# A change to a kernel

A Trainium2 kernel in raw Bass. Each change is traced through the code before it is run; then its result is given, and at the end why.

## The inputs

From the reference program:

~~~python
kernel_name = 'mk_gnn_preln_d4_gnn_r32_642b5a'
~~~

The reference program's inputs, by name, type and shape:

~~~text
x: float32 [3125, 128]
src: int32 [53125]
dst: int32 [53125]
edge_attr_128: float32 [53125, 128]
L0_gnn_W1: float32 [256, 128]
L0_gnn_b1: float32 [128]
L0_gnn_W2: float32 [128, 128]
L0_gnn_b2: float32 [128]
L1_gnn_u: float32 [32, 128]
L1_gnn_W1: float32 [256, 128]
L1_gnn_b1: float32 [128]
L1_gnn_W2: float32 [128, 128]
L1_gnn_b2: float32 [128]
L2_gnn_W1: float32 [128, 64]
L2_gnn_b1: float32 [64]
L2_gnn_W2: float32 [64, 128]
L2_gnn_b2: float32 [128]
L3_gnn_msg_w1: float32 [384, 128]
L3_gnn_msg_b1: float32 [128]
L3_gnn_msg_w2: float32 [128, 128]
L3_gnn_msg_b2: float32 [128]
L3_gnn_upd_w1: float32 [256, 128]
L3_gnn_upd_b1: float32 [128]
L3_gnn_upd_w2: float32 [128, 128]
L3_gnn_upd_b2: float32 [128]
~~~

## The kernel

This version passes the check below. Parts that the changes do not touch are left out, as marked.

~~~python
import numpy as np
import concourse.bass as bass
from concourse import mybir
from contextlib import ExitStack, contextmanager
F32 = mybir.dt.float32
I32 = mybir.dt.int32
BF16 = mybir.dt.bfloat16
F16 = mybir.dt.float16
U8 = mybir.dt.uint8
BYTES = {F32: 4, I32: 4, BF16: 2, F16: 2, U8: 1}
ALU = mybir.AluOpType
ACT = mybir.ActivationFunctionType
AX = mybir.AxisListType
P = 128
N, E, D, H2 = 3125, 53125, 128, 64
NB = -(-N // P)
NP = NB * P
NLAST = N - (NB - 1) * P
EC = -(-E // P)
EP = EC * P
ELAST = E - (EC - 1) * P
ET = -(-EC // P)
NK = NB + 1
G = 2
SLOT = G * P
SLOTS = (E + NB * (SLOT - 1)) // SLOT
BUF = 8
SLOTS = -(-SLOTS // BUF) * BUF
ST = -(-SLOTS // P)
RW = D + 2
# ... lines 31 to 36 stand in the diff
KC = 4
W = 24
PAIRS = EC // 2
HW = NB * W
HBLOCKS = 16
WS = BANK // HBLOCKS
LIMIT = 254.0
FAST, GENERAL = 0, 1
ROWB = 4
HOTB = 4
class Signal:
    path = None
# ... lines 49 to 52 left out
        if Signal.path not in self.on_path:
            self.on_path[Signal.path] = self.make()
        return self.on_path[Signal.path]
    def at(self, n):
        return self.base.get(Signal.path, 0) + n
    def passed(self, n):
        self.base[Signal.path] = self.at(n)
@contextmanager
def path(which):
    Signal.path = which
    yield
    Signal.path = None
class Space:
    def __init__(self, flat, dt):
        self.flat, self.unit, self.used = flat, BYTES[dt], 0
    def again(self):
        self.used = 0
    def take(self, shape, dt=F32):
        size = -(-int(np.prod(shape[1:])) * BYTES[dt] // 4) * 4
        first, self.used = self.used, self.used + size
# ... lines 73 to 81 left out
def banks():
    return [(k, BANK * k, min(BANK, NP - BANK * k)) for k in range(BANKS)]
def build(nc, x, src, dst, ea, l0, l1, l2, l3, out):
    ctx = ExitStack()
    with ctx:
        nc_ctx = ctx.enter_context(nc.allow_non_contiguous_dma(reason="small tables and bias columns"))
        def sb(name, shape, dt=F32):
            return ctx.enter_context(nc.sbuf_tensor(name, shape, dt))
        made_signals = [0]
        def signal(name):
            def make():
                made_signals[0] += 1
                return ctx.enter_context(nc.semaphore(f"{name}_{made_signals[0]}"))
            return Signal(make)
        def on(register):
            def wrap(f):
                @register
                def _(eng):
                    if Signal.path is None:
                        f(eng)
                    else:
                        with eng.If(eng.value_load(flags[0:1, Signal.path:Signal.path + 1], min_val=0, max_val=1)):
                            f(eng)
            return wrap
        def dram(name, shape, dt=F32):
            return nc.dram_tensor(name, shape, dt, kind="Internal").ap()
        rows_by_src = dram("rows_by_src", (EP, RW))
        rows_by_dst = dram("rows_by_dst", (EP, RW))
        tab_i_dram = [dram(f"tab_i{k}", (2, ST * P), I32) for k in range(2)]
# ... lines 111 to 117 stand in the diff
        n_nm = sb("n_nm", [P, NB, D])
        n_flat = n_nm[:, :, :].rearrange("p b f -> p (b f)")
        hid_t = n_flat
        by_dst = sb("by_dst", [P, 2, NP])
        agg_dst, cnt_bc = by_dst[:, 0, :], by_dst[:, 1, :]
        agg_sum = sb("agg_sum", [P, NP])
        dinv_bc = sb("dinv_bc", [P, NP])
# ... lines 125 to 129 left out
        between = sb("between", [P, NB, NP], U8)
# ... lines 131 to 135 left out
        iota = sb("iota", [P, P])
        iota_b = sb("iota_b", [P, P], BF16)
        iota_w = sb("iota_w", [P, HW], F16)
        part = sb("part", [P, 1])
        slot_id = sb("slot_id", [P, ST])
        place = sb("place", [P, G])
        ident = sb("ident", [P, P])
# ... lines 143 to 150 left out
        w2_g = sb("w2_g", [H2, D])
        w_msg = sb("w_msg", [P, 3, D])
        w2_msg = sb("w2_msg", [P, D])
        w_upd = sb("w_upd", [P, 2, D])
        w2_upd = sb("w2_upd", [P, D])
        b_cols = sb("b_cols", [P, 4])
        b_rows = sb("b_rows", [1, 6, D])
        b1_row = sb("b1_row", [1, H2])
        tab_row = sb("tab_row", [1, 2, 2, ST * P], I32)
        tab_bc = sb("tab_bc", [P, 2, 2, ST * P])
        shift = sb("shift", [P, 2, SLOTS, G])
# ... lines 162 to 167 stand in the diff
        pair_i = grid_space.take([P, EC, 2], I32)
# ... lines 169 to 174 stand in the diff
        lo_i = space.take([P, EC], I32)
        lo_f = space.take([P, EC])
        buck = space.take([P, EC])
        hot = space.take([P, NK, EC], BF16)
        ranks = space.take([P, EC])
        picked = space.take([P, EC])
        pos = space.take([P, EC])
        cnt = space.take([P, NK])
        tot = space.take([P, NK])
        first = space.take([P, NK])
        offs = space.take([P, NK])
        need_i = space.take([P, NB], I32)
        need = space.take([P, NB])
        ends = space.take([P, NB])
        slack = space.take([P, NB])
        passed = space.take([P, ST, NB])
        past = space.take([P, ST, NB])
        blk = space.take([P, ST])
        start = space.take([P, ST])
        tab_i = space.take([P, 2, ST], I32)
        tab_f = space.take([P, 2, ST])
# ... lines 196 to 204 stand in the diff
        lo_s = rows_space.take([P, EC])
        key_w = rows_space.take([P, EC])
        wide_hot = hots_space.take([P, 2 * HOTB, HW], BF16)
        low_hot = hots_space.take([P, 2 * HOTB, P], BF16)
        win_hot = hots_space.take([P, 2 * HOTB, W])
        acc = ctx.enter_context(nc.psum_tensor("acc", [P, 8 * BANK], F32))
        loaded = signal("loaded")
# ... lines 212 to 222 left out
        cleared = signal("cleared")
# ... lines 224 to 227 left out
        with nc.Block() as block:
            @on(block.sync)
            def _(sp):
                def load(to, of):
                    sp.dma_start(to, of).then_inc(loaded.h, 16)
# ... lines 233 to 251 left out
            def _(pool):
                pool.iota(iota_i[:, :], [[1, P]], base=0, channel_multiplier=0)
                pool.iota(wide_i[:, :], [[1, HW]], base=0, channel_multiplier=0)
                pool.iota(part_i[:, :], [[1, 1]], base=0, channel_multiplier=1)
                pool.iota(slot_i[:, :], [[P, ST]], base=0, channel_multiplier=1)
                pool.iota(place_i[:, :], [[1, G]], base=0, channel_multiplier=G).then_inc(iotas.h, 1)
            @on(block.vector)
            def _(dve):
                dve.memset(x_nm[:, NB - 1, :], 0.0).then_inc(vec.h, 1)
                dve.memset(idx_i[:, :, full:full + P], NP).then_inc(vec.h, 1)
# ... lines 262 to 265 left out
                dve.tensor_copy(iota[:, :], iota_i[:, :]).then_inc(vec.h, 1)
                dve.tensor_copy(iota_b[:, :], iota_i[:, :])
                dve.tensor_copy(iota_w[:, :], wide_i[:, :])
                dve.tensor_copy(part[:, :], part_i[:, :]).then_inc(vec.h, 1)
# ... lines 270 to 277 left out
        with nc.Block() as block:
            @on(block.vector)
            def _(dve):
                dve.tensor_copy(idx_f[:, :, :], idx_i[:, :, :]).then_inc(vec.h, 1)
                for k in range(2):
                    dve.wait_ge(turned_in.h, turned_in.at(k + 1))
                    dve.tensor_copy(keys[:, k, :], acc[:, BANK * k:BANK * k + EC])
                    dve.tensor_copy(pair_i[:, :, k], acc[:, BANK * k:BANK * k + EC])
            @on(block.tensor)
            def _(pe):
                pe.wait_ge(vec.h, vec.at(1))
                for k in range(2):
                    for t in range(ET):
                        w = min(P, EC - t * P)
                        last = pe.transpose(acc[:, BANK * k + t * P:BANK * k + t * P + w], idx_f[0:w, k, t * P:t * P + P], ident[0:w, 0:w])
# ... lines 293 to 295 left out
        def order(which):
            with nc.Block() as block:
                @on(block.vector)
                def _(dve):
# ... lines 300 to 309 left out
                    for b in range(NK):
                        ins = dve.tensor_scalar(hot[:, b, :], buck[:, :], float(b), 0.0, ALU.is_equal, ALU.add,
                                                accum_out=cnt[:, b:b + 1])
                    n[0] += 1
                    ins.then_inc(vec.h, 1)
# ... lines 315 to 350 left out
                def _(pe):
                    pe.wait_ge(cnt_ready.h, cnt_ready.at(1))
                    pe.matmul(acc[:, 0:NK], lower[:, :], cnt[:, :], start=True, stop=True)
                    pe.matmul(acc[:, BANK:BANK + NK], ones[:, 0:P], cnt[:, :], start=True, stop=True).then_inc(sums.h, 1)
                @on(block.sync)
                def _(sp):
# ... lines 357 to 361 left out
                    sp.dma_start(tab_bc[:, which, :, :], tab_f_dram[which].partition_broadcast(P)).then_inc(tabs_in.h, 16)
# ... lines 363 to 369 left out
        with nc.Block() as block:
            @on(block.vector)
            def _(dve):
                n = [0]
                def step(ins):
                    n[0] += 1
                    ins.then_inc(vec.h, 1)
                    dve.wait_ge(vec.h, vec.at(n[0]))
                dve.memset(low_bound[:, :], -LIMIT)
                step(dve.tensor_scalar(win_f[:, :], keys[0:1, 1, :].rearrange("p (m j) -> p m j", j=2)[:, :, 0:1].rearrange("p m a -> p (m a)"),
                                       float(NP - W), None, ALU.min))
                dve.tensor_copy(win_i[:, :], win_f[:, :])
# ... lines 382 to 391 stand in the diff
                dve.memset(between[:, 16:NB, :].rearrange("p b n -> p (b n)").bitcast(F32), 0.0)
            @on(block.gpsimd)
            def _(pool):
                pool.wait_ge(vec.h, vec.at(7))
                pool.memset(between[:, 0:16, :].rearrange("p b n -> p (b n)").bitcast(F32), 0.0)
            @on(block.tensor)
            def _(pe):
                pe.wait_ge(vec.h, vec.at(1))
                pe.matmul(acc[:, 0:PAIRS], ones[0:1, 0:P], win_f[:, :], start=True, stop=True).then_inc(sums.h, 1)
# ... lines 401 to 411 left out
        PG = KC // 2
        def scatter_rows(which, rows_out, with_windows):
# ... lines 414 to 418 left out
            with nc.Block() as block:
                @on(block.sync)
                def _(sp):
                    def body(it, fresh, ends_here):
                        for q in range(ROWB):
# ... lines 424 to 434 left out
                            if ends_here and q == ROWB - 1:
                                sp.dma_start(srow[:, q, 0:KC - 1, 0:D],
                                             ea[e:e + (KC - 1) * P, :].rearrange("(c p) f -> p c f", p=P)).then_inc(row_in[q].h, 16)
                                sp.dma_start(srow[0:ELAST, q, KC - 1, 0:D], ea[(EC - 1) * P:E, :]).then_inc(row_in[q].h, 16)
                            else:
                                sp.dma_start(srow[:, q, :, 0:D],
                                             ea[bass.ds(e, KC * P), :].rearrange("(c p) f -> p c f", p=P)).then_inc(row_in[q].h, 16)
# ... lines 442 to 445 left out
                def _(pool):
                    def body(it, fresh, ends_here):
                        for q in range(ROWB):
                            pool.wait_ge(staged.h, staged.at(q + 1) + it * ROWB)
                            pool.wait_ge(row_in[q].h, row_in[q].at(16 + 16 * (ends_here and q == ROWB - 1)) + it * 16)
                            pool.sem_inc(cleared.h, 1)
# ... lines 452 to 455 left out
                def is_first(it, i):
                    return isinstance(it, int) and it == 0 and i < 0
                @on(block.vector)
                def _(dve):
                    def collect(it, i):
                        first = dve.value_load(win_i[0:1, bass.ds(it * (ROWB * PG) + i, 1)], min_val=0, max_val=NP - W)
# ... lines 462 to 470 left out
                    def body(it, fresh, ends_here):
                        for q in range(ROWB):
# ... lines 473 to 479 left out
                            for i in range(q * PG, q * PG + PG):
                                if not is_first(it, i - HOTB):
                                    dve.wait_ge(pair_done.h, pair_done.at(i + 1 - HOTB) + it * (ROWB * PG))
                                for j in range(2):
# ... lines 484 to 486 left out
                                    ins = dve.tensor_scalar(win_hot[:, h, :], iota[:, 0:W], place_w[:, at], None, ALU.is_equal)
# ... lines 488 to 529 left out
        rows = rows_space.take([P, BUF, G, RW])
        onehot = hots_space.take([P, BUF * G, P])
# ... lines 532 to 535 left out
        slot_in = [signal(f"slot_in{q}") for q in range(BUF)]
        hot_ready = signal("hot_ready")
# ... lines 538 to 541 left out
        MLOOPS = SLOTS // MB
# ... lines 543 to 549 left out
        def column(eng, which, slot):
            return eng.value_load(tab_row[0:1, which, 1, bass.ds(slot, 1)], min_val=0, max_val=NP - P)
        def first_row(eng, which, slot):
            return eng.value_load(tab_row[0:1, which, 0, bass.ds(slot, 1)], min_val=0, max_val=E - SLOT)
        def sum_edges(which, rows_in, keep, to, on_act=None):
# ... lines 555 to 593 left out
                    def _(act):
                        on_act(act)
# ... lines 596 to 633 left out
            def _(pe):
                pe.wait_ge(vec.h, vec.at(1))
                pe.matmul(acc[0:1, 0:3], ones[:, 0:1], odd[:, :], start=True, stop=True).then_inc(sums.h, 1)
# ... lines 637 to 689 left out
        first_mm = signal("first_mm")
        hidden = signal("hidden")
        second_mm = signal("second_mm")
        added = signal("added")
# ... lines 694 to 731 left out
        def dense(parts, bias, w2, row, rows_in, to_x=True):
# ... lines 733 to 753 left out
                def _(act):
                    for k, c, w in banks():
                        act.wait_ge(first_mm.h, first_mm.at(k + 1))
                        act.activation(hid_t[:, c:c + w], acc[:, BANK * (k % 2):BANK * (k % 2) + w], ACT.Relu, bias=bias)\
                           .then_inc(hidden.h, 1)
# ... lines 759 to 769 left out
            def _(pool):
                pool.tensor_tensor(agg_sum[:, :], agg_sum[:, :], agg_dst, ALU.add)
            @on(block.vector)
            def _(dve):
                dve.tensor_scalar(h_t[:, :], cnt_bc, 1.0, None, ALU.add).then_inc(vec.h, 1)
                dve.wait_ge(rooted.h, rooted.at(1))
                dve.reciprocal(dinv_bc[:, :], hid_t).then_inc(vec.h, 1)
                dve.wait_ge(sums.h, sums.at(1))
                dve.tensor_copy(dinv_nm[:, :], acc[:, 0:NB])
            @on(block.scalar)
            def _(act):
                act.wait_ge(vec.h, vec.at(1))
                act.activation(hid_t, h_t[:, :], ACT.Sqrt).then_inc(rooted.h, 1)
            @on(block.tensor)
            def _(pe):
                pe.wait_ge(vec.h, vec.at(2))
                for b in range(NB):
                    last = pe.matmul(acc[:, b:b + 1], dinv_bc[0:1, b * P:b * P + P], ones[0:1, 0:1], start=True, stop=True)
                last.then_inc(sums.h, 1)
# ... lines 789 to 796 left out
        table_out = signal("table_out")
        gathered = [signal(f"gathered{q}") for q in range(BUF)]
        idx_ready = signal("idx_ready")
# ... lines 800 to 805 left out
        parted = signal("parted")
# ... lines 807 to 812 left out
        def store_table(sp, table, tile):
            sp.dma_start(table.rearrange("(b p) f -> p b f", p=P), tile).then_inc(table_out.h, 16)
            sp.wait_ge(table_out.h, table_out.at(16))
        slot_onehot, idxq, got = flight_buffers()
# ... lines 817 to 865 left out
        def spread():
# ... lines 867 to 875 left out
            with path(FAST):
                with nc.Block() as block:
# ... lines 878 to 915 left out
                    def _(pe):
                        pe.wait_ge(parted.h, parted.at(4))
                        def body(it, fresh, blocks=UB):
                            for u in range(blocks):
# ... lines 920 to 923 left out
                                for b in range(NB):
                                    last = pe.matmul(acc[:, u * BANK:u * BANK + 3 * H2], exact[:, u % 2, b, :], z_parts[:, b, :],
# ... lines 926 to 934 left out
            with path(GENERAL):
                with nc.Block() as block:
                    @on(block.sync)
                    def _(sp):
                        store_table(sp, z_table, z_nm)
                table_out.passed(16)
                gather_z(z_table)
                with nc.Block() as block:
                    @on(block.vector)
                    def _(dve):
                        for k, c, w in banks():
                            ins = dve.tensor_copy(agg_sum[0:H2, c:c + w], acc[0:H2, c:c + w])
# ... lines 947 to 950 left out
                    def _(pe):
                        pe.wait_ge(first_mm.h, first_mm.at(1))
                        for b in range(NB):
                            last = pe.transpose(acc[:, b * H2:b * H2 + H2], agg_sum[0:H2, b * P:b * P + P], ident[0:H2, 0:H2])
                        last.then_inc(turned_out.h, 1)
                first_mm.passed(1)
                turned_out.passed(1)
        with nc.Block() as block:
            @on(block.vector)
            def _(dve):
                for k, c, w in banks():
                    dve.tensor_tensor(h_t[:, c:c + w], h_t[:, c:c + w], dinv_bc[:, c:c + w], ALU.mult).then_inc(added.h, 1)
                dve.wait_ge(first_mm.h, first_mm.at(1))
                dve.tensor_copy(z_nm, acc[:, 0:NB * H2].rearrange("p (b f) -> p b f", f=H2))
            @on(block.tensor)
            def _(pe):
                for k, c, w in banks():
                    pe.wait_ge(added.h, added.at(k + 1))
                    for b in range(4 * k, 4 * k + w // P):
                        last = pe.matmul(acc[:, b * H2:b * H2 + H2], h_t[:, b * P:b * P + P], w1_g[:, :], start=True, stop=True)
# ... lines 971 to 974 left out
        with nc.Block() as block:
            @on(block.tensor)
            def _(pe):
                pe.matmul(acc[:, 0:H2], ones[0:1, 0:P], b1_row[:, :], start=True, stop=True).then_inc(first_mm.h, 1)
            @on(block.vector)
            def _(dve):
                dve.tensor_tensor(y_nm, y_nm, z_nm, ALU.add).then_inc(vec.h, 1)
                dve.wait_ge(vec.h, vec.at(1))
                dve.tensor_tensor(y_nm, y_nm, dinv_z, ALU.mult).then_inc(vec.h, 1)
                dve.wait_ge(vec.h, vec.at(2))
                dve.wait_ge(first_mm.h, first_mm.at(1))
# ... lines 986 to 992 left out
        with nc.Block() as block:
            @on(block.vector)
            def _(dve):
                dve.tensor_tensor(y_nm, y_nm, z_nm, ALU.add).then_inc(vec.h, 1)
                dve.wait_ge(vec.h, vec.at(1))
                dve.tensor_tensor(y_nm, y_nm, dinv_z, ALU.mult).then_inc(vec.h, 1)
                for k, c, w in banks():
                    dve.wait_ge(second_mm.h, second_mm.at(k + 1))
# ... lines 1001 to 1003 left out
            def _(pe):
                pe.wait_ge(vec.h, vec.at(2))
                for k, c, w in banks():
                    for b in range(w // P):
                        last = pe.transpose(acc[0:H2, c + b * P:c + b * P + P], y_nm[:, 4 * k + b, :], ident[:, :])
                    last.then_inc(turned_out.h, 1)
                for k, c, w in banks():
                    pe.wait_ge(hidden.h, hidden.at(k + 1))
                    pe.matmul(acc[:, c:c + w], ones[0:1, 0:P], b_rows[0:1, 2:3, :].broadcast_to([1, w // P, D]), start=True, stop=False)
                    for b in range(w // P):
                        last = pe.matmul(acc[:, c + b * P:c + b * P + P], h_t[0:H2, c + b * P:c + b * P + P], w2_g[:, :],
                                         start=False, stop=b == w // P - 1)
                    last.then_inc(second_mm.h, 1)
            @on(block.scalar)
            def _(act):
                for k, c, w in banks():
                    act.wait_ge(turned_out.h, turned_out.at(k + 1))
                    act.activation(h_t[0:H2, c:c + w], acc[0:H2, c:c + w], ACT.Copy).then_inc(hidden.h, 1)
# ... lines 1022 to 1026 left out
        q_nm = agg_dst.rearrange("p (b f) -> p b f", f=D)
        with nc.Block() as block:
            @on(block.tensor)
            def _(pe):
                for k, c, w in banks():
                    for b in range(w // P):
                        last = pe.matmul(acc[:, c + b * P:c + b * P + P], h_t[:, c + b * P:c + b * P + P], w_msg[:, 0, :], start=True, stop=True)
                    last.then_inc(first_mm.h, 1)
                for k, c, w in banks():
                    pe.wait_ge(added.h, added.at(k + 1))
                    pe.matmul(acc[:, c:c + w], ones[0:1, 0:P], b_rows[0:1, 4:5, :].broadcast_to([1, w // P, D]), start=True, stop=False)
                    for b in range(w // P):
                        last = pe.matmul(acc[:, c + b * P:c + b * P + P], h_t[:, c + b * P:c + b * P + P], w_msg[:, 1, :],
                                         start=False, stop=b == w // P - 1)
                    last.then_inc(second_mm.h, 1)
            @on(block.vector)
            def _(dve):
                for k, c, w in banks():
                    dve.wait_ge(first_mm.h, first_mm.at(k + 1))
                    dve.tensor_copy(p_nm[:, :, :].rearrange("p b f -> p (b f)")[:, c:c + w], acc[:, c:c + w]).then_inc(added.h, 1)
            @on(block.scalar)
# ... lines 1048 to 1072 stand in the diff
        plus = signal("plus")
# ... lines 1074 to 1264 stand in the diff
            sum_messages(False)
        with nc.Block() as block:
            @on(block.vector)
            def _(dve):
                dve.tensor_scalar(dinv_bc[0:1, :], cnt_bc[0:1, :], 1.0, None, ALU.min).then_inc(vec.h, 1)
                for k, c, w in banks():
                    dve.tensor_scalar(hid_t[:, c:c + w], cnt_bc[:, c:c + w], 1.0, None, ALU.max).then_inc(vec.h, 1)
# ... lines 1272 to 1274 left out
                    dve.tensor_tensor(hid_t[:, c:c + w], agg_sum[:, c:c + w], hid_t[:, c:c + w], ALU.mult).then_inc(first_mm.h, 1)
            @on(block.tensor)
            def _(pe):
                for k, c, w in banks():
                    pe.wait_ge(first_mm.h, first_mm.at(k + 1))
                    pe.matmul(acc[:, c:c + w], w2_msg[:, :], hid_t[:, c:c + w], start=True, stop=False)
                    pe.matmul(acc[:, c:c + w], b_rows[0:1, 5, :], dinv_bc[0:1, c:c + w], start=False, stop=True).then_inc(second_mm.h, 1)
            @on(block.scalar)
            def _(act):
                for k, c, w in banks():
                    act.wait_ge(second_mm.h, second_mm.at(k + 1))
                    act.activation(agg_dst[:, c:c + w], acc[:, c:c + w], ACT.Copy)
# ... lines 1287 to 1293 left out
            def _(sp):
                sp.dma_start(out[0:(NB - 1) * P, :].rearrange("(b p) f -> p b f", p=P), x_nm[:, 0:NB - 1, :]).then_inc(out_done.h, 16)
                sp.dma_start(out[(NB - 1) * P:N, :], x_nm[0:NLAST, NB - 1, :]).then_inc(out_done.h, 16)
                sp.wait_ge(out_done.h, out_done.at(32))
# ... lines 1298 to 1315 left out
~~~

## The check

Each version is built for the chip and then run in the instruction-level simulator with its race detector on. The run must end, and the outputs must be finite and agree with the reference within bounds. A version can fail by a data race, a semaphore race, a deadlock, NaN or inf, wrong values, a read of memory that it has not written, or a refusal by the build. The simulator fills memory that was never written with NaN and refuses most reads of bytes that still belong to an earlier tile. The race detector takes semaphore waits and drains, with what follows from them, as order. Queue order serves between TensorE's matmuls and transposes, except in the row-tile case below; on another engine it does not order a compute instruction's write after an earlier compute instruction's read, whatever the distance. It also counts as data races, when nothing orders them, two engines on one PSUM bank and 32-partition quadrant, reads included; two matmuls from different row tiles of one tiling mode into one bank and quadrant; and two Pool instructions in which different Q7 cores both read or both write the same 16 partitions, the cores being counted from each operand's start partition. A wait on an engine's compute instruction covers its earlier compute instructions. Most reads of SBUF or PSUM bytes last written under another tensor's name are refused, padding included.

## Change 1, to the kernel above

~~~diff
--- before.py
+++ after.py
@@ -31,6 +31,9 @@
 BANK = 512
 BANKS = -(-NP // BANK)
 MB = 4
+FL = 8
+MR = 4
+DG = 4
 UB = 6
 MASKED = 4096.0
 EPS = 1e-5
@@ -111,7 +114,7 @@
         tab_f_dram = [dram(f"tab_f{k}", (2, ST * P)) for k in range(2)]
         z_table = dram("z_table", (NP, H2))
         p_table = dram("p_table", (NP, D))
-        q_table = dram("q_table", (NP, D))
+        q_table = dram("q_table", (NP * 3, D), BF16)
         cnt_dram = dram("cnt_dram", (NP,))
         x_nm = sb("x_nm", [P, NB, D])
         h_t = sb("h_t", [P, NP])
@@ -162,6 +165,9 @@
         win_f = sb("win_f", [1, PAIRS])
         win_i = sb("win_i", [1, PAIRS], I32)
         place_w = sb("place_w", [P, EC])
+        win_nodes = sb("win_nodes", [3 * W, PAIRS])
+        in_win = sb("in_win", [3 * W, 1])
+        in_win_i = sb("in_win_i", [3 * W, 1], I32)
         src_g = sb("src_g", [P, EC], I32)
         grid_space = Space(dinv_bc[:, :], F32)
         keys = grid_space.take([P, 2, EC])
@@ -169,6 +175,9 @@
         pos_i = grid_space.take([P, 2, EC], I32)
         posq = sb("posq", [P, ROWB, KC], I32)
         space = Space(between[:, :, :].rearrange("p b n -> p (b n)"), U8)
+        rel = space.take([P, SLOTS * G])
+        src_i = space.take([P, SLOTS * G], I32)
+        slot_space = Space(space.flat[:, space.used:NB * NP], U8)
         idx_i = space.take([P, 2, ET * P], I32)
         idx_f = space.take([P, 2, ET * P])
         buck_i = space.take([P, EC], I32)
@@ -196,9 +205,6 @@
         hot_lo = space.take([P, 4, P], BF16)
         wide_i = space.take([P, HW], I32)
         cnt_nm = space.take([P, NB])
-        rel = space.take([P, SLOTS * G])
-        src_i = space.take([P, SLOTS * G], I32)
-        slot_space = Space(space.flat[:, space.used:NB * NP], U8)
         rows_space = Space(h_t[:, :], F32)
         hots_space = Space(n_flat, F32)
         srow = rows_space.take([P, ROWB, KC, RW])
@@ -382,10 +388,14 @@
                 dve.wait_ge(sums.h, sums.at(1))
                 step(dve.tensor_tensor(place_w[:, :].rearrange("p (m j) -> p m j", j=2), keys[:, 1, :].rearrange("p (m j) -> p m j", j=2),
                                        acc[:, 0:PAIRS].rearrange("p (m a) -> p m a", a=1).broadcast_to([P, PAIRS, 2]), ALU.subtract))
+                dve.tensor_scalar(in_win_i[:, :], part[0:3 * W, :], 43.0, None, ALU.mult)
                 step(dve.tensor_scalar(picked[:, :], place_w[:, :], 0.0, 0.0, ALU.is_lt, ALU.add, accum_out=odd[:, 0:1]))
+                dve.tensor_scalar(in_win_i[:, :], in_win_i[:, :], 7, None, ALU.logical_shift_right)
                 step(dve.tensor_scalar(picked[:, :], place_w[:, :], float(W), 0.0, ALU.is_ge, ALU.add, accum_out=odd[:, 1:2]))
                 step(dve.scalar_tensor_tensor(lo_s[:, :], buck[:, :], -float(P), keys[:, 0, :], ALU.mult, ALU.add))
+                dve.tensor_copy(in_win[:, :], in_win_i[:, :])
                 step(dve.scalar_tensor_tensor(key_w[:, :], buck[:, :], float(W), place_w[:, :], ALU.mult, ALU.add))
+                dve.tensor_scalar(win_nodes[:, :], acc[0:3 * W, 0:PAIRS], in_win[:, :], None, ALU.add)
                 step(dve.tensor_scalar(src_g[:, :], keys[:, 0, :], float(NP - 1), None, ALU.min))
                 ins = dve.memset(by_dst[:, :, :], 0.0)
                 ins.then_inc(vec.h, 1)
@@ -1048,25 +1058,61 @@
             def _(act):
                 for k, c, w in banks():
                     act.wait_ge(second_mm.h, second_mm.at(k + 1))
-                    act.activation(agg_dst[:, c:c + w], acc[:, c:c + w], ACT.Copy).then_inc(hidden.h, 1)
+                    act.activation(agg_dst[:, c:c + w], acc[:, c:c + w], ACT.Copy)
             @on(block.sync)
             def _(sp):
                 sp.wait_ge(added.h, added.at(BANKS))
                 store_table(sp, p_table, p_nm[:, :, :])
-                sp.wait_ge(hidden.h, hidden.at(BANKS))
-                sp.dma_start(q_table.rearrange("(b p) f -> p b f", p=P), q_nm).then_inc(table_out.h, 16)
-                sp.wait_ge(table_out.h, table_out.at(32))
-        for s, k in ((first_mm, BANKS), (added, BANKS), (second_mm, BANKS), (hidden, BANKS), (table_out, 32)):
+        for s, k in ((first_mm, BANKS), (added, BANKS), (second_mm, BANKS), (table_out, 16)):
             s.passed(k)
+        with path(FAST):
+            slot_space.again()
+            q_parts = slot_space.take([P, NB, 3, D], BF16)
+            def part_of(k, c, w):
+                return q_parts[:, c // D:(c + w) // D, k, :]
+            def by_block(flat, c, w):
+                return flat[:, c:c + w].rearrange("p (b f) -> p b f", f=D)
+            with nc.Block() as block:
+                @on(block.scalar)
+                def _(act):
+                    for k, c, w in banks():
+                        act.activation(part_of(0, c, w), by_block(agg_dst, c, w), ACT.Copy).then_inc(first_mm.h, 1)
+                    for k, c, w in banks():
+                        act.wait_ge(added.h, added.at(k + 1))
+                        act.activation(part_of(1, c, w), by_block(n_flat, c, w), ACT.Copy).then_inc(second_mm.h, 1)
+                @on(block.vector)
+                def _(dve):
+                    dve.memset(agg_sum[:, :], 0.0)
+                    for k, c, w in banks():
+                        dve.wait_ge(first_mm.h, first_mm.at(k + 1))
+                        dve.tensor_tensor(by_block(n_flat, c, w), by_block(agg_dst, c, w), part_of(0, c, w), ALU.subtract).then_inc(added.h, 1)
+                    for k, c, w in banks():
+                        dve.wait_ge(second_mm.h, second_mm.at(k + 1))
+                        dve.tensor_tensor(part_of(2, c, w), by_block(n_flat, c, w), part_of(1, c, w), ALU.subtract).then_inc(hidden.h, 1)
+                @on(block.sync)
+                def _(sp):
+                    sp.wait_ge(second_mm.h, second_mm.at(BANKS))
+                    sp.wait_ge(hidden.h, hidden.at(BANKS))
+                    store_table(sp, q_table.rearrange("(n k) f -> n (k f)", k=3), q_parts[:, :, :, :].rearrange("p b k f -> p b (k f)"))
+            for s in (first_mm, second_mm, hidden, added):
+                s.passed(BANKS)
+            table_out.passed(16)
+        with path(GENERAL):
+            with nc.Block() as block:
+                @on(block.vector)
+                def _(dve):
+                    dve.memset(agg_sum[:, :], 0.0)
         slot_space.again()
-        onehot = slot_space.take([P, MB * G, P])
-        idxq = slot_space.take([P, MB, G], I32)
-        got = slot_space.take([P, MB * G, D])
-        rows = slot_space.take([P, MB, G, D])
-        turned = slot_space.take([P, 2, 2 * P])
-        msg = slot_space.take([P, 2, D])
-        relued = slot_space.take([P, 2, D])
-        q_win = slot_space.take([W, MB, D])
+        onehot = slot_space.take([P, FL * G, P])
+        idxq = slot_space.take([P, FL, G], I32)
+        got = slot_space.take([P, FL, G * D])
+        rows = slot_space.take([P, FL, G, D])
+        turned = slot_space.take([P, 2, 2 * G * P])
+        msg = slot_space.take([P, MR, G * D])
+        relued = slot_space.take([P, MR, G, D])
+        q_win = slot_space.take([3 * W, FL, D], BF16)
+        win_turned = slot_space.take([3 * W, FL, SLOT], BF16)
+        dst_of = slot_space.take([3 * W, 2, DG * SLOT], I32)
         turn = signal("turn")
         turn_out = signal("turn_out")
         made = signal("made")
@@ -1074,191 +1120,178 @@
         cut = signal("cut")
         collected = signal("collected")
         summed = signal("summed")
-        win_in = [signal(f"win_in{q}") for q in range(MB)]
-        CH = MB * G
+        win_in = [signal(f"win_in{q}") for q in range(FL)]
+        dst_in = [signal(f"dst_in{h}") for h in range(2)]
         def sum_messages(windows):
-            loops, width = (PAIRS // MB, W) if windows else (MLOOPS, P)
+            loops, width = (PAIRS // FL, W) if windows else (SLOTS // FL, P)
+            T_AT, M_AT, S_AT = 0, 2 * BANK, (2 + MR) * BANK
             def first_node(eng, n):
                 if windows:
                     return eng.value_load(win_i[0:1, bass.ds(n, 1)], min_val=0, max_val=NP - W)
                 return column(eng, 1, n)
-            def chunk(i):
-                return (i % CH) // G, i % G
             def is_first(it, i):
                 return isinstance(it, int) and it == 0 and i < 0
+            def slot_of(i):
+                return i % MR
+            def stages(eng, *lagged, ends=False):
+                def body(it, fresh, **at_end):
+                    for i in range(FL):
+                        for stage, lag in lagged:
+                            more = at_end if lag == 0 else {}
+                            if i >= lag:
+                                stage(it, i - lag, **more)
+                            elif not fresh:
+                                stage(it - 1, i - lag + FL, **more)
+                if ends:
+                    body(0, True, ends_here=False)
+                    with eng.Fori(1, loops - 1) as it:
+                        body(it, False, ends_here=False)
+                    body(loops - 1, False, ends_here=True)
+                else:
+                    body(0, True)
+                    with eng.Fori(1, loops) as it:
+                        body(it, False)
+                for i in range(FL, FL + max(lag for _, lag in lagged)):
+                    for stage, lag in lagged:
+                        if lag > i - FL:
+                            stage(loops - 1, i - lag)
             with nc.Block() as block:
                 @on(block.sync)
                 def _(sp):
-                    def body(it, fresh, ends_here):
-                        for q in range(MB):
-                            if windows:
-                                first = first_node(sp, it * MB + q)
-                                e = (it * MB + q) * SLOT
+                    def load(it, q, ends_here):
+                        n = it * FL + q
+                        if windows:
+                            first, e = first_node(sp, n), n * SLOT
+                        else:
+                            row = first_row(sp, 1, n)
+                        if not (isinstance(it, int) and it == 0):
+                            sp.wait_ge(made.h, made.at(q + 1 - FL) + it * FL)
+                        if not windows:
+                            sp.dma_start(rows[:, q, :, :], rows_by_dst[bass.ds(row, SLOT), 0:D].rearrange("(p j) w -> p j w", j=G))\
+                              .then_inc(slot_in[q].h, 16)
+                            return
+                        if q % DG == 0:
+                            if ends_here and q + DG == FL:
+                                sp.dma_start(dst_of[:, q // DG, 0:E - n * SLOT], dst[n * SLOT:E].partition_broadcast(3 * W))\
+                                  .then_inc(dst_in[q // DG].h, 16)
                             else:
-                                row = first_row(sp, 1, it * MB + q)
-                            if not fresh:
-                                sp.wait_ge(made.h, made.at((q + 1) * G - CH) + it * CH)
-                            if not windows:
-                                sp.dma_start(rows[:, q, :, :], rows_by_dst[bass.ds(row, SLOT), 0:D].rearrange("(p j) w -> p j w", j=G))\
-                                  .then_inc(slot_in[q].h, 16)
-                                continue
-                            if ends_here and q == MB - 1:
-                                sp.dma_start(rows[:, q, 0, :], ea[e:e + P, :]).then_inc(slot_in[q].h, 16)
-                                sp.dma_start(rows[0:ELAST, q, 1, :], ea[e + P:E, :]).then_inc(slot_in[q].h, 16)
-                            else:
-                                sp.dma_start(rows[:, q, :, :], ea[bass.ds(e, SLOT), :].rearrange("(j p) w -> p j w", j=G))\
-                                  .then_inc(slot_in[q].h, 16)
-                            sp.dma_start(q_win[:, q, :], q_table[bass.ds(first, W), :]).then_inc(win_in[q].h, 16)
-                    body(0, True, False)
-                    with sp.Fori(1, loops - 1) as it:
-                        body(it, False, False)
-                    body(loops - 1, False, True)
+                                sp.dma_start(dst_of[:, q // DG, :], dst[bass.ds(e, DG * SLOT)].partition_broadcast(3 * W))\
+                                  .then_inc(dst_in[q // DG].h, 16)
+                        if ends_here and q == FL - 1:
+                            sp.dma_start(rows[:, q, 0, :], ea[e:e + P, :]).then_inc(slot_in[q].h, 16)
+                            sp.dma_start(rows[0:ELAST, q, 1, :], ea[e + P:E, :]).then_inc(slot_in[q].h, 16)
+                        else:
+                            sp.dma_start(rows[:, q, :, :], ea[bass.ds(e, SLOT), :].rearrange("(j p) w -> p j w", j=G))\
+                              .then_inc(slot_in[q].h, 16)
+                        sp.dma_start(q_win[:, q, :], q_table[bass.ds(first * 3, 3 * W), :]).then_inc(win_in[q].h, 16)
+                    stages(sp, (load, 0), ends=True)
                 @on(block.gpsimd)
                 def _(pool):
-                    def body(it, fresh):
-                        for q in range(MB):
-                            pool.wait_ge(idx_ready.h, idx_ready.at(q + 1) + it * MB)
-                            if not fresh:
-                                pool.wait_ge(plus.h, plus.at((q + 1) * G - CH) + it * CH)
-                            pool.sem_inc(cleared.h, 1)
-                            for j in range(G):
-                                pool.indirect_dma_start(got[:, q * G + j, :], None, p_table,
-                                                        bass.IndirectOffsetOnAxis(ap=idxq[:, q, j:j + 1], axis=0)).then_inc(gathered[q].h, 16)
-                    body(0, True)
-                    with pool.Fori(1, loops) as it:
-                        body(it, False)
+                    def gather(it, q):
+                        pool.wait_ge(idx_ready.h, idx_ready.at(q + 1) + it * FL)
+                        if not (isinstance(it, int) and it == 0):
+                            pool.wait_ge(plus.h, plus.at(q + 1 - FL) + it * FL)
+                        pool.sem_inc(cleared.h, 1)
+                        for j in range(G):
+                            pool.indirect_dma_start(got[:, q, j * D:(j + 1) * D], None, p_table,
+                                                    bass.IndirectOffsetOnAxis(ap=idxq[:, q, j:j + 1], axis=0)).then_inc(gathered[q].h, 16)
+                    stages(pool, (gather, 0))
                 @on(block.vector)
                 def _(dve):
                     places, sources = (place_w, src_g) if windows else (rel, src_i)
+                    def index(it, q, ends_here):
+                        n = it * FL + q
+                        if not (isinstance(it, int) and it == 0):
+                            dve.wait_ge(gathered[q].h, gathered[q].at(0) + it * (16 * G))
+                        dve.tensor_copy(idxq[:, q, :], sources[:, bass.ds(n * G, G)]).then_inc(idx_ready.h, 1)
+                        if not (isinstance(it, int) and it == 0):
+                            dve.wait_ge(summed.h, summed.at(q + 1 - FL) + it * FL)
+                        if windows:
+                            if q % DG == 0:
+                                dve.wait_ge(dst_in[q // DG].h, dst_in[q // DG].at(16) + it * 16)
+                            w = ELAST + P if ends_here and q == FL - 1 else SLOT
+                            dve.tensor_scalar(win_turned[:, q, 0:w], dst_of[:, q // DG, q % DG * SLOT:q % DG * SLOT + w],
+                                              win_nodes[:, bass.ds(n, 1)], None, ALU.is_equal)
+                        for j in range(G):
+                            ins = dve.tensor_scalar(onehot[:, q * G + j, 0:width], iota[:, 0:width], places[:, bass.ds(n * G + j, 1)], None,
+                                                    ALU.is_equal)
+                        ins.then_inc(hot_ready.h, 1)
                     def add(it, i):
-                        q, j = chunk(i)
-                        dve.wait_ge(made.h, made.at(i + 1) + it * CH)
-                        dve.wait_ge(gathered[q].h, gathered[q].at(16 * G) + it * (16 * G))
-                        if not is_first(it, i - 2):
-                            dve.wait_ge(cut.h, cut.at(i - 1) + it * CH)
-                        dve.tensor_tensor(msg[:, i % 2, :], acc[:, (2 + i % 2) * BANK:(2 + i % 2) * BANK + P], got[:, i, :], ALU.add)\
-                           .then_inc(plus.h, 1)
-                    def collect(it, q):
-                        col = first_node(dve, it * MB + q)
-                        dve.wait_ge(summed.h, summed.at((q + 1) * G) + it * CH)
-                        if not is_first(it, q - 1):
-                            dve.wait_ge(collected.h, collected.at(q) + it * MB)
-                        o = (4 + q % 2) * BANK
+                        dve.wait_ge(made.h, made.at(i + 1) + it * FL)
+                        dve.wait_ge(gathered[i].h, gathered[i].at(16 * G) + it * (16 * G))
+                        if not is_first(it, i - MR):
+                            dve.wait_ge(cut.h, cut.at(i + 1 - MR) + it * FL)
+                        o = M_AT + slot_of(i) * BANK
+                        dve.tensor_tensor(msg[:, slot_of(i), :], acc[:, o:o + G * D], got[:, i, :], ALU.add).then_inc(plus.h, 1)
+                    def collect(it, i):
+                        col = first_node(dve, it * FL + i)
+                        dve.wait_ge(summed.h, summed.at(i + 1) + it * FL)
+                        if not is_first(it, i - 1):
+                            dve.wait_ge(collected.h, collected.at(i) + it * FL)
+                        o = S_AT + i % 2 * BANK
                         dve.tensor_tensor(agg_sum[:, bass.ds(col, width)], agg_sum[:, bass.ds(col, width)], acc[:, o:o + width], ALU.add)\
                            .then_inc(collected.h, 1)
-                    dve.memset(agg_sum[:, :], 0.0).then_inc(parted.h, 1)
-                    dve.wait_ge(parted.h, parted.at(1))
-                    def body(it, fresh):
-                        for q in range(MB):
-                            n = it * MB + q
-                            if not fresh:
-                                dve.wait_ge(gathered[q].h, gathered[q].at(0) + it * (16 * G))
-                            dve.tensor_copy(idxq[:, q, :], sources[:, bass.ds(n * G, G)]).then_inc(idx_ready.h, 1)
-                            if q >= BEHIND:
-                                collect(it, q - BEHIND)
-                            elif not fresh:
-                                collect(it - 1, q - BEHIND + MB)
-                            for j in range(G):
-                                if not fresh:
-                                    dve.wait_ge(summed.h, summed.at(q * G + j + 1 - CH) + it * CH)
-                                dve.tensor_scalar(onehot[:, q * G + j, 0:width], iota[:, 0:width], places[:, bass.ds(n * G + j, 1)], None,
-                                                  ALU.is_equal).then_inc(hot_ready.h, 1)
-                                i = q * G + j - HEAD
-                                if i >= 0:
-                                    add(it, i)
-                                elif not fresh:
-                                    add(it - 1, i + CH)
-                    HEAD, BEHIND = 2 * G, 3
-                    body(0, True)
-                    with dve.Fori(1, loops) as it:
-                        body(it, False)
-                    for q in range(MB, MB + BEHIND):
-                        collect(loops - 1, q - BEHIND)
-                        for i in range(q * G - HEAD, min((q + 1) * G - HEAD, CH)):
-                            add(loops - 1, i)
+                    stages(dve, (index, 0), (add, 4), (collect, 6), ends=True)
                 @on(block.scalar)
                 def _(act):
                     def out_of_psum(it, i):
-                        act.wait_ge(turn.h, turn.at(i + 1) + it * CH)
+                        act.wait_ge(turn.h, turn.at(i + 1) + it * FL)
                         if not is_first(it, i - 2):
-                            act.wait_ge(made.h, made.at(i - 1) + it * CH)
-                        o = i % 2 * BANK
-                        if width < P:
-                            act.activation(turned[0:width, i % 2, P:2 * P], acc[0:width, o + P:o + 2 * P], ACT.Copy)
-                            act.activation(turned[:, i % 2, 0:P], acc[:, o:o + P], ACT.Copy).then_inc(turn_out.h, 1)
-                        else:
-                            act.activation(turned[:, i % 2, :], acc[:, o:o + 2 * P], ACT.Copy).then_inc(turn_out.h, 1)
+                            act.wait_ge(made.h, made.at(i - 1) + it * FL)
+                        o, w = T_AT + i % 2 * BANK, G * P * (1 if windows else 2)
+                        act.activation(turned[:, i % 2, 0:w], acc[:, o:o + w], ACT.Copy).then_inc(turn_out.h, 1)
                     def relu(it, i):
-                        act.wait_ge(plus.h, plus.at(i + 1) + it * CH)
-                        if not is_first(it, i - 2):
-                            act.wait_ge(summed.h, summed.at(i - 1) + it * CH)
-                        act.activation(relued[:, i % 2, :], msg[:, i % 2, :], ACT.Relu).then_inc(cut.h, 1)
-                    def body(it, fresh):
-                        for i in range(CH):
-                            out_of_psum(it, i)
-                            if i >= 1:
-                                relu(it, i - 1)
-                            elif not fresh:
-                                relu(it - 1, CH - 1)
-                    body(0, True)
-                    with act.Fori(1, loops) as it:
-                        body(it, False)
-                    relu(loops - 1, CH - 1)
+                        act.wait_ge(plus.h, plus.at(i + 1) + it * FL)
+                        if not is_first(it, i - MR):
+                            act.wait_ge(summed.h, summed.at(i + 1 - MR) + it * FL)
+                        act.activation(relued[:, slot_of(i), :, :].rearrange("p j f -> p (j f)"), msg[:, slot_of(i), :], ACT.Relu).then_inc(cut.h, 1)
+                    stages(act, (out_of_psum, 0), (relu, 2))
                 @on(block.tensor)
                 def _(pe):
-                    def turn_chunk(it, i, ends_here):
-                        q, j = chunk(i)
-                        pe.wait_ge(hot_ready.h, hot_ready.at(i + 1) + it * CH)
-                        if j == 0:
-                            pe.wait_ge(slot_in[q].h, slot_in[q].at(16 + 16 * (windows and ends_here and q == MB - 1)) + it * 16)
+                    def turn_rows(it, i, ends_here):
+                        if not windows:
+                            pe.wait_ge(hot_ready.h, hot_ready.at(i + 1) + it * FL)
+                        pe.wait_ge(slot_in[i].h, slot_in[i].at(16 + 16 * (windows and ends_here and i == FL - 1)) + it * 16)
                         if not is_first(it, i - 2):
-                            pe.wait_ge(turn_out.h, turn_out.at(i - 1) + it * CH)
-                        o = i % 2 * BANK
-                        pe.transpose(acc[:, o:o + P], rows[:, q, j, :], ident[:, :])
-                        pe.transpose(acc[0:width, o + P:o + 2 * P], onehot[:, i, 0:width], ident[:, :]).then_inc(turn.h, 1)
-                    def product(it, i, col):
-                        q, j = chunk(i)
-                        pe.wait_ge(turn_out.h, turn_out.at(i + 1) + it * CH)
-                        if windows and j == 0:
-                            pe.wait_ge(win_in[q].h, win_in[q].at(16) + it * 16)
+                            pe.wait_ge(turn_out.h, turn_out.at(i - 1) + it * FL)
+                        o = T_AT + i % 2 * BANK
+                        for j in range(G):
+                            last = pe.transpose(acc[:, o + j * P:o + (j + 1) * P], rows[:, i, j, :], ident[:, :])
+                        if not windows:
+                            for j in range(G):
+                                last = pe.transpose(acc[:, o + (G + j) * P:o + (G + j + 1) * P], onehot[:, i * G + j, :], ident[:, :])
+                        last.then_inc(turn.h, 1)
+                    def product(it, i):
+                        if windows:
+                            pe.wait_ge(win_in[i].h, win_in[i].at(16) + it * 16)
+                        else:
+                            col = column(pe, 1, it * FL + i)
+                        pe.wait_ge(hot_ready.h, hot_ready.at(i + 1) + it * FL)
+                        pe.wait_ge(turn_out.h, turn_out.at(i + 1) + it * FL)
+                        if not is_first(it, i - MR):
+                            pe.wait_ge(plus.h, plus.at(i + 1 - MR) + it * FL)
+                        for j in range(G):
+                            o, t = M_AT + slot_of(i) * BANK + j * P, i % 2
+                            pe.matmul(acc[:, o:o + P], turned[:, t, j * P:(j + 1) * P], w_msg[:, 2, :], start=True, stop=False)
+                            if windows:
+                                last = pe.matmul(acc[:, o:o + P], win_turned[:, i, j * P:(j + 1) * P], q_win[:, i, :], start=False, stop=True)
+                            else:
+                                last = pe.matmul(acc[:, o:o + P], turned[:, t, (G + j) * P:(G + j + 1) * P], agg_dst[:, bass.ds(col, P)],
+                                                 start=False, stop=True)
+                        last.then_inc(made.h, 1)
+                    def total(it, i):
+                        pe.wait_ge(cut.h, cut.at(i + 1) + it * FL)
                         if not is_first(it, i - 2):
-                            pe.wait_ge(plus.h, plus.at(i - 1) + it * CH)
-                        o = (2 + i % 2) * BANK
-                        pe.matmul(acc[:, o:o + P], turned[:, i % 2, 0:P], w_msg[:, 2, :], start=True, stop=False)
-                        pe.matmul(acc[:, o:o + P], turned[0:width, i % 2, P:2 * P], q_win[:, q, :] if windows else agg_dst[:, bass.ds(col, P)],
-                                  start=False, stop=True).then_inc(made.h, 1)
-                    def total(it, i):
-                        q, j = chunk(i)
-                        pe.wait_ge(cut.h, cut.at(i + 1) + it * CH)
-                        if j == 0 and not is_first(it, q - 2):
-                            pe.wait_ge(collected.h, collected.at(q - 1) + it * MB)
-                        o = (4 + q % 2) * BANK
-                        pe.matmul(acc[:, o:o + width], relued[:, i % 2, :], onehot[:, i, 0:width], start=j == 0, stop=j == G - 1)\
-                          .then_inc(summed.h, 1)
-                    def column_of(n):
-                        return None if windows else column(pe, 1, n)
-                    def body(it, fresh, ends_here):
-                        if not fresh:
-                            product_col = column_of(it * MB - 1)
-                        for i in range(CH):
-                            turn_chunk(it, i, ends_here)
-                            if i >= 1:
-                                product(it, i - 1, product_col)
-                            elif not fresh:
-                                product(it - 1, CH - 1, product_col)
-                            if i % G == 0:
-                                product_col = column_of(it * MB + i // G)
-                            if i >= 3:
-                                total(it, i - 3)
-                            elif not fresh:
-                                total(it - 1, CH + i - 3)
-                    body(0, True, False)
-                    with pe.Fori(1, loops - 1) as it:
-                        body(it, False, False)
-                    body(loops - 1, False, True)
-                    product(loops - 1, CH - 1, column_of(loops * MB - 1))
-                    for i in range(CH - 3, CH):
-                        total(loops - 1, i)
+                            pe.wait_ge(collected.h, collected.at(i - 1) + it * FL)
+                        o = S_AT + i % 2 * BANK
+                        for j in range(G):
+                            last = pe.matmul(acc[:, o:o + width], relued[:, slot_of(i), j, :], onehot[:, i * G + j, 0:width],
+                                             start=j == 0, stop=j == G - 1)
+                        last.then_inc(summed.h, 1)
+                    stages(pe, (turn_rows, 0), (product, 1), (total, 3), ends=True)
+            steps = loops * FL
+            for s in (turn, turn_out, made, plus, cut, summed, hot_ready, idx_ready, collected):
+                s.passed(steps)
         with path(FAST):
             sum_messages(True)
         with path(GENERAL):
~~~

### Trace

1. The hunks in order.
 - Constants `FL = 8`, `MR = 4`, `DG = 4`.
 - `q_table` becomes `(NP * 3, D)` bf16.
 - New SBUF tensors `win_nodes`, `in_win`, `in_win_i` on 72 partitions.
 - `rel` and `src_i` move to the front of `space`; `slot_space` now starts behind them.
 - Five DVE instructions build `in_win` and `win_nodes` (reads PSUM bank 0).
 - `agg_dst` is split into three bf16 parts on the FAST path, stored to `q_table`; `agg_sum` is cleared in its own block.
 - `sum_messages` takes a whole slot of two chunks per step, with PSUM banks 0-1 (T), 2-5 (M) and 6-7 (S), `dst_of` halves with `dst_in`, and a `stages` helper for every engine.

2. Constants. EC = 416, PAIRS = 208, so the windowed run has `loops` = 26; ELAST = 53125 - 53120 = 5. SLOTS = 232, giving 29 general loops. Both divide by 8.

3. Does the moved `slot_space` hold the buffers? `between` is 25*3200 = 80000 bytes and `rel` plus `src_i` take 3712, leaving 76288. The new takes are 4*8192 (`onehot`, `got`, `rows`, `dst_of`) + 4*4096 (`turned`, `msg`, `relued`, `win_turned`) + 2048 + 64 = 51264. `q_parts` takes 19200. Both fit. Scratch from `space` now lies under `slot_space`; its remaining users are in omitted lines, so nothing is decided from them.

4. Is `in_win` the floor of p/3? At p = 71, 71*43 = 3053 and 3053 >> 7 = 23; at p = 2, 86 >> 7 = 0; at p = 3, 129 >> 7 = 1. Each read of `in_win_i` or `in_win` comes after a `step(...)` that increments `vec` and waits, and that wait covers the instruction written before it. The seven steps counted by the pool's `vec.at(7)` are unchanged. `win_nodes[r, m]` is therefore first + r//3, and PSUM bank 0 still holds the broadcast windows.

5. The three-part split. ACT writes part 0 and increments `first_mm`; DVE waits before subtracting into `n_flat`; ACT waits `added` before part 1; DVE waits `second_mm` before part 2, which also orders its own earlier `n_flat` write through ACT. The DMA waits `second_mm` and `hidden`. Table row 3n+k is node n, part k, matching `bass.ds(first * 3, 3 * W)`, whose top is 3*3176 + 72 = 9600. Closed by those waits. The Trainium skill's ScalarE page supports ACT's plain copies here, and all these operands are SBUF.

6. Tail of the windows. At the last trip q = 4 gives n = 204, offset 52224, with 901 edges left. `dst_of[:, 1, 0:901]` is written; q = 7 reads columns 768 to 768+133 = 901. Columns 133-255 of `win_turned` keep the preceding trip's finite values, and the unread rows of `rows` likewise; padded edges drop out through `onehot`. No unwritten read.

7. PSUM and ring buffers. `turned` parity waits `made` of i-2; T banks wait `turn_out` of i-2; an M bank waits `plus` of i-4; an S bank waits `collected` of i-2; `relued` waits `summed` of i-4; `got` waits `plus` eight earlier; `win_turned` and `onehot` wait `summed` eight earlier, and `total` follows `product` on PE. These reuse distances agree with 2, 4 and 8 slots.

8. Can the lags deadlock? DVE at index(1,0) waits `summed` 1, from total(0,0) at PE step 3, needing `cut` 1 and `plus` 1. DVE issued add(0,0) at step 4 of trip 0, before index(1,0). PE reaches step 3 after product(0,2), which needs only `hot_ready` 3. The chain runs.

9. Who holds back the `dst_of` refill? Half 0 is one buffer for four slots: it is written when `q % DG == 0`, and read by index(it,0) to index(it,3) in `dve.tensor_scalar(win_turned[:, q, 0:w], dst_of[:, q // DG, ...`. The only release wait on sync is `sp.wait_ge(made.h, made.at(q + 1 - FL) + it * FL)`. For it = 1, q = 0 that is `made` >= 1, meaning product(0,0) has finished.

10. What does product(0,0) imply about DVE? It waits `win_in[0]`, `hot_ready` >= 1 and `turn_out` >= 1; the `plus` wait is skipped by `is_first`. `hot_ready` 1 comes from index(0,0). PE has done turn_rows(0,0) and turn_rows(0,1), which with `windows` set wait only `slot_in`. So index(0,1), index(0,2) and index(0,3) have no path into that value. Yet after it sync issues `dst_of[:, 0, :]` for edges 2048 to 3071 over edges 0 to 1023.

11. Does an indirect chain close it in a middle trip? Before product(it-1,0), PE does total(it-2,5), needing `cut` and so `plus` of add(it-2,5), which DVE issues after index(it-1,1). That covers slot 1 only; index(it-1,2) and index(it-1,3) remain free. Half 1 is alike: `made` of slot 4 follows total(it-1,1), whose add comes after index(it-1,5), leaving 6 and 7 unordered. Sync's earlier waits concern older `made` values, and `dst_in` orders only DMA before read. `first_node` reads `win_i` and adds no order with DVE.

12. Would issue order rescue it? Sync and DVE are separate queues; the Trainium skill's overview says engines run in parallel and synchronize only through semaphores. The DMA's latency may let the reads win in time, so values may well stay right, but it is not an ordering.

13. Weighing. The dtype split, sizes, tail and other rings close. The `dst_of` write in trip 1 against the DVE reads of trip 0 is unordered on every schedule of the FAST path, and a race detector working from semaphore order should report it ahead of any value comparison. The forecast is a data race in SBUF; the remaining doubt is in the omitted lines and in how the detector treats accesses well apart in time.

Verdict before the run: it fails with a data race (chance of passing: 12 in 100).

### Result

The version failed with a data race.

~~~text
RaceCondition: Single-core race (core 0)
WRITE(between) without proper synchronization with prior op READ(between) which is DVE instruction #3229, but this WRITE is only synchronized with DVE instructions through #3227. The current op is SDMA packets on HWDGE queue of SP (qSPDynamicHW) engines 0,1,2,3,4,5,6,7,8,9,10,11 (#390 on engine 0).
Prior Instruction I-9229 : DVE TensorScalarPtr out=[dt.bfloat16@between_set+21600:[[40000, 72], [1, 256]]] in=[dt.int32@between_set+11952:[[20000, 72], [1, 256]], dt.float32@win_nodes_set+1:[[208, 72], [1, 1]]] op0=AluOpType.is_equal reverse0=False op1=AluOpType.bypass reverse1=False apply_transpose=False is_tensor_scalar_addr=False is_scalar_tensor_tensor=False is_tensor_tensor_scan=False negate_second_output=False 
Current Instruction I-8633 :  SP DMACopy out=[dt.int32@between_set+11696:[[20000, 72], [1, 1024]], R64[SP_bcreg0_lo:SP_bcreg0_hi]] in=[dt.int32@in_dst_set:R[SP_tmp_8631][[0, 72], [1, 1024]], R64[SP_bcreg0_lo:SP_bcreg0_hi]] queue=qSPDynamicHW mode=Copy oob_is_err=True cce_op=AluOpType.bypass single_packet=False ant_dge_precooked=True  update:S[dst_in0_92]+=16
~~~

## Trying a fix

Steps 9 to 11 found it. READ I-9229 is index(0,1): `win_nodes_set+1`, `dst_of` column 11952 - 11696 = 256. The SP write refills that half, ordered only through DVE #3227, not #3229. The refill must wait on `hot_ready` for the half's fourth reader.

~~~diff
--- before.py
+++ after.py
@@ -1172,4 +1172,6 @@
                             return
                         if q % DG == 0:
+                            if not (isinstance(it, int) and it == 0):
+                                sp.wait_ge(hot_ready.h, hot_ready.at(q + DG - FL) + it * FL)
                             if ends_here and q + DG == FL:
                                 sp.dma_start(dst_of[:, q // DG, 0:E - n * SLOT], dst[n * SLOT:E].partition_broadcast(3 * W))\
~~~

For q = 0 and 4 the counts are it * 8 - 4 and it * 8: index(it-1,3) and index(it-1,7), the last readers of each half. Their increment follows the `win_turned` write on DVE, so it covers every read. Those steps need only loads that sync issued earlier, so no cycle of waits appears. Later increments come from DVE in order. The remaining risk is a fault that the stopped run hid, in the tail or the general path. Chance of passing: 86 in 100.

The patched version passed the check.

The run confirms that the wait closes the reported race and that no other fault shows, on the one schedule simulated and not on a chip. No printed line shows that this run entered the GENERAL branch, so the try's doubt about the general path stands. The try's "need only loads that sync issued earlier" says too little: those steps also wait on `gathered` and `summed` from the trip before theirs, and DVE reaches them through earlier `add` and `collect` steps. All of these rest on slots that sync has already loaded, so no cycle follows. The patch cures the fault. It holds a refill to the half's last reading step and no further. Slot q's `rows` and `q_win` loads now queue behind the wait as well. Another mend would refill each slot's 256 columns separately.

## Why change 1 failed

A refill must be ordered after every read of the bytes it replaces. The Trainium skill's overview supplies the rule that the engines synchronize only through semaphores. Before the change there was no `dst_of`: each slot's loads had buffers of their own, so `made` of that slot sufficed. A chip could be harmed (not run): in later trips DVE can sit in `add` waiting on a gather while the refill overwrites values that index slot 3 has still to read.

The trace in hindsight. Steps 9 and 10 decided it: one release wait for a buffer read four times, and `made` 1 reaching only index(0,0). The run bears out the first of the three reads that step 10 listed; step 11's middle-trip and half 1 claims recount correctly but no run reported them. The patched version waits for both halves.
False: step 1, "Five DVE instructions build", where the diff adds four; also there "`agg_sum` is cleared in its own block", true on GENERAL only, since FAST clears it inside the split block. Step 8, "which needs only `hot_ready` 3": product(0,2) also waits `win_in[2]` and `turn_out` 3.
The result settles step 13's doubt about the detector. Step 3 left the users of the old scratch to omitted lines; the passing run showed no fault there.

To carry over. When one DMA buffer is made to serve several loop steps, check that its refill is ordered after every step that reads it; a release count carried over from one-buffer-per-step code may cover only the first of them.
